# A change to a kernel

A Trainium2 kernel in raw Bass. Each change is traced through the code before it is run; then its result is given, and at the end why.

## The inputs

The reference program's inputs, by name, type and shape:

~~~text
x: float32 [32, 64, 1024]
cond_128: float32 [32, 128]
fside_S_0: float32 [64]
L0_cond_W0: float32 [128, 128]
L0_cond_b0: float32 [128]
L0_cond_W1: float32 [128, 128]
L0_cond_b1: float32 [128]
L0_cond_W2: float32 [128, 8]
L0_cond_b2: float32 [8]
L0_cond_weight: float32 [8, 64, 64, 1]
L0_cond_bias_k: float32 [8, 64]
L0_ffn_gate_w: float32 [1024, 8]
L0_ffn_expert_w: float32 [8, 1024, 1024]
L1_cond_weight: float32 [64, 16, 9]
L1_cond_c_weight: float32 [64, 128]
L1_ffn_weight: float32 [1024, 1024]
L1_ffn_lora_A: float32 [8, 1024, 16]
L1_ffn_lora_B: float32 [8, 16, 1024]
L1_ffn_gw1: float32 [32, 1024]
L1_ffn_gb1: float32 [32]
L1_ffn_ln_gamma: float32 [32]
L1_ffn_ln_beta: float32 [32]
L1_ffn_gw2: float32 [8, 32]
L1_ffn_gb2: float32 [8]
~~~

## The kernel

This version passes the check below. Parts that the changes do not touch are left out, as marked.

~~~python
from contextlib import ExitStack
import numpy as np
import concourse.bass as bass
from concourse import mybir
ALU = mybir.AluOpType
ACT = mybir.ActivationFunctionType
AX = mybir.AxisListType
F32 = mybir.dt.float32
F32R = mybir.dt.float32r
I32 = mybir.dt.int32
U32 = mybir.dt.uint32
P = 128
B, CH, H = 32, 64, 1024
N = B * CH
NT = N // P
E = 8
K8 = 8
SLOTS = 2 * NT + E - 1
HC = H // P
HALF = H // 2
R = 16
HG = 4 * E
TAPS, PAD = 9, 4
PH = 4
CP = P // PH
CQ = CH // CP
WINS = (TAPS - 1 + PH - 1) // PH + 1
MW = (H + 2 * PAD) // PH
MC = H // PH // P
CAPACITY = int(3.0 * N / E)
ALPHA = 1.0 / R
TQ = NT * P // HALF
TG = NT // TQ
LN_EPS = 1e-5
CREDIT, DMA_CREDIT = 1, 16
G1W = E * R + HG
def columns(widths):
    at, out = 0, {}
    for name, w in widths:
        out[name] = (at, at + w)
        at += w
    return out, at
CA, CA_W = columns([("emb", B), ("w0", P), ("w1", P), ("w2", K8), ("b0", 1), ("b1", 1), ("b2", K8),
                    ("gate", HC * E), ("kern", K8 * CH), ("kbias", K8), ("ident", P), ("tri", P),
                    ("ones", P), ("iota", P), ("thr", NT - 1), ("cw", CH), ("fside", CH), ("tok", NT)])
CB, CB_W = columns([("gb1", HG), ("gamma", HG), ("beta", HG), ("gb2", E), ("gw2", E * HG)])
class Chain:
    def __init__(self, eng, sem, base=0):
        self.eng, self.sem, self.base, self.n = eng, sem, base, 0
    def add(self, ins):
        ins.then_inc(self.sem, 1)
        self.n += 1
        return self.n
    def wait(self, n=None):
        self.eng.wait_ge(self.sem, self.base + (self.n if n is None else n))
    def link(self, ins):
        self.add(ins)
        self.wait()
def build(nc, x, x_t, consts_a, consts_b, expert_w, conv_w, down_w, lora_b, out):
    ctx = ExitStack()
    with ctx:
        def sb(name, shape, dt=F32):
            return ctx.enter_context(nc.sbuf_tensor(name, shape, dt))
        def sem(name):
            return ctx.enter_context(nc.semaphore(name))
        def dram(name, shape, dt=F32):
            return nc.dram_tensor(name, shape, dt, kind="Internal").ap()
        c0_d = dram("c0_scratch", [N, H])
        y_d = dram("y_scratch", [(SLOTS + 1) * P, H])
        CTX_BANKS = (2, 3, 6, 7)
        bank = [ctx.enter_context(nc.psum_tensor(f"bank{i}", [P, 512], F32)) for i in range(8)]
        ca = sb("ca", [P, CA_W])
        cb = sb("cb", [P, CB_W])
        conv_sb = sb("conv_sb", [P, WINS, CQ, P])
        down_sb = sb("down_sb", [P, HC, G1W])
        lora_sb = sb("lora_sb", [P, H])
        def c(name, rows=P):
            a, b = CA[name]
            return ca[0:rows, a:b]
        def d(name):
            a, b = CB[name]
            return cb[:, a:b]
        with nc.sbuf_tensor("weights_1", [P, 2, HC, H], F32R) as weights_1:
            pass
        res = sb("res", [P, NT, H])
# ... lines 86 to 94 left out
        work = sb("work", [P, 8 * H])
        def row(i, n=1):
            return work[:, i * H:(i + n) * H]
        x_sb = [[row(0), row(1)], [res[:, 0, :], res[:, 1, :]]]
        xt_sb = [[row(2), row(3)], [res[:, 2, :], res[:, 3, :]]]
        c0_sb = [row(4), row(5)]
        raw0 = row(6)
        oh_lo = row(7)[:, 0:4 * P].rearrange("p (m n) -> p m n", m=4)
        oh_hi = row(7)[:, 4 * P:8 * P].rearrange("p (m n) -> p m n", m=4)
        raw = [row(i) for i in range(4)]
        yo = row(6)
        xg = row(7)
        yg = [row(0, 2).rearrange("p (k n) -> p k n", k=2),
              row(2, 2).rearrange("p (k n) -> p k n", k=2)]
        c1 = row(4).rearrange("p (c m) -> p c m", c=HC)
        down_all = row(6, 2).rearrange("p (t n) -> p t n", t=NT)
        x1p = sb("x1p", [P, 2, CQ, MW])
        ctxb = sb("ctxb", [P, B, CH])
        warm = sb("warm", [P, 2])
        h0 = sb("h0", [P, B])
        h1 = sb("h1", [P, B])
        at_l = sb("at_l", [B, K8])
        at_m = sb("at_m", [B, 1])
        at_n = sb("at_n", [B, 1])
# ... lines 119 to 167 left out
        sd = sb("sd", [P, 1])
        rs = sb("rs", [P, 1])
        hn = sb("hn", [P, HG])
        hp = scratch[:, :].rearrange("p (e h) -> p e h", h=HG)
        gl = sb("gl", [P, E])
        gt = sb("gt", [P, E])
        mx2 = sb("mx2", [P, 8])
        ix2 = sb("ix2", [P, 8], U32)
        ixf2 = sb("ixf2", [P, 2])
        mx2_all = sb("mx2_all", [P, NT, 2])
        oh_all = row(5)[:, 4 * P:4 * P + 2 * NT * E].rearrange("p (t k e) -> p t k e", t=NT, k=2)
        acc2 = sb("acc2", [P, 2 * E])
        allow = sb("allow", [P, 2 * E])
        g2 = sb("g2", [P, NT, 2])
        w2_all = row(5)[:, 6 * P:6 * P + NT * E].rearrange("p (t e) -> p t e", e=E)
        up_hi, up_lo = w_hi[0][:, 0:2, 0:HALF], w_lo[0][:, 0:2, 0:HALF]
        twt_hi, twt_lo = w_hi[0][:, 2:2 + TQ, 0:HALF], w_lo[0][:, 2:2 + TQ, 0:HALF]
        s_apart = sem("s_apart")
        s_const = sem("s_const")
        s_x = [[sem(f"s_x_{p}_{j}") for j in range(2)] for p in range(2)]
        s_xt = [[sem(f"s_xt_{p}_{j}") for j in range(2)] for p in range(2)]
        s_raw0 = sem("s_raw0")
        s_raw = [sem(f"s_raw_{j}") for j in range(4)]
        s_hi = sem("s_hi")
        s_lo = sem("s_lo")
# ... lines 193 to 196 left out
        s_init = sem("s_init")
# ... lines 198 to 210 left out
        s_cst = [sem(f"s_cst_{j}") for j in range(2)]
# ... lines 212 to 239 left out
        s_y0 = sem("s_y0")
        s_y1 = sem("s_y1")
        s_pad = sem("s_pad")
        s_pall = sem("s_pall")
        s_pc = sem("s_pc")
        s_yg = [sem(f"s_yg_{j}") for j in range(2)]
        s_xr = [sem(f"s_xr_{j}") for j in range(2)]
        s_chC = sem("s_chC")
        s_x1 = sem("s_x1")
        s_rel = sem("s_rel")
        s_cv = sem("s_cv")
        s_c1 = sem("s_c1")
        s_ch = sem("s_ch")
        s_cl = sem("s_cl")
        s_g1 = sem("s_g1")
        s_g1e = sem("s_g1e")
        s_ve = sem("s_ve")
        s_sd = sem("s_sd")
        s_m0 = sem("s_m0")
# ... lines 259 to 265 left out
        s_ex2 = sem("s_ex2")
        s_tw = sem("s_tw")
        s_twt = sem("s_twt")
        s_th = sem("s_th")
        s_tl = sem("s_tl")
        s_uh = sem("s_uh")
        s_ul = sem("s_ul")
        s_up = sem("s_up")
        s_fin = sem("s_fin")
        s_out = sem("s_out")
        tile_rows = lambda t: bass.ds(t * P, P)
        block = ctx.enter_context(nc.Block())
        def slots(eng, body):
            with eng.Fori(0, E // 2) as pair:
                for odd in range(2):
                    e = pair * 2 + odd
                    first = eng.value_load(cum[0:1, bass.ds(e, 1)], min_val=0, max_val=SLOTS)
                    count = eng.value_load(cnt[0:1, bass.ds(e, 1)], min_val=1, max_val=NT)
                    body(first, 0, e, odd, True)
                    with eng.Fori(1, count) as t:
                        body(first + t, t, e, odd, False)
        def wait_apart(eng, sem_, value):
            eng.wait_ge(sem_, value)
            eng.sem_inc(s_apart, 1)
        @block.sync
        def _(sp):
            for credited in (s_y0, s_y1, s_cst[0], s_cst[1]):
                sp.sem_inc(credited, DMA_CREDIT)
            for credited in (s_e0, s_e1, s_tb, s_g1e, s_me0, s_me1, s_a2):
                sp.sem_inc(credited, CREDIT)
            sp.dma_start(ca[:, :], consts_a).then_inc(s_const, 16)
            def load_x(rows, p, j):
                sp.dma_start(x_sb[p][j], x[rows, :]).then_inc(s_x[p][j], 16)
            def load_xt(rows, p, j):
                sp.dma_start(xt_sb[p][j], x_t[rows, :]).then_inc(s_xt[p][j], 16)
            def load_raw0(k):
                sp.dma_start(raw0, expert_w[0, k, :, :].rearrange("o p n -> p (o n)")).then_inc(s_raw0, 16)
            for p in range(2):
                for j in range(2):
# ... lines 305 to 307 left out
                if p == 0:
                    load_raw0(bass.ds(0, 1))
            def phase_a(it, p, row0, ahead, nxt):
                if ahead is not None:
                    sp.wait_ge(s_g, it + 1)
                    for j in range(2):
                        load_xt(bass.ds(ahead[j], P), p, j)
                for j in range(2):
# ... lines 316 to 318 left out
                    sp.wait_ge(s_cev[j], 2 * (it + 1))
                    sp.dma_start(c0_d[bass.ds(row0[j], P), :], c0_sb[j]).then_inc(s_cst[j], 16)
                if nxt is not None:
                    sp.wait_ge(s_lo, it + 1)
# ... lines 323 to 329 left out
            for p in range(2):
                it = NT // 2 - 2 + p
                phase_a(it, p, [(it * 2 + j) * P for j in range(2)], None, bass.ds(it + 1, 1) if p == 0 else None)
            def load_raw(e, half):
                for k in range(HC // 2):
                    sp.dma_start(raw[k], expert_w[e, half * (HC // 2) + k, :, :].rearrange("o p n -> p (o n)")).then_inc(s_raw[k], 16)
            for j in range(2):
                sp.wait_ge(s_c[j], NT // 2)
            sp.wait_ge(s_xg, 16)
            load_raw(bass.ds(1, 1), 0)
            for j in range(2):
                sp.wait_ge(s_cst[j], 16 * (NT // 2) + DMA_CREDIT)
            sp.wait_ge(s_cum, 1)
            def store0(g, rows):
                sp.wait_ge(s_e0, g + 1 + CREDIT)
                sp.dma_start(y_d[rows, 0:HALF], yo[:, 0:HALF]).then_inc(s_y0, 16)
            def store1(g, rows):
                sp.wait_ge(s_e1, g + 1 + CREDIT)
                sp.dma_start(y_d[rows, HALF:H], yo[:, HALF:H]).then_inc(s_y1, 16)
            def expert(e, last):
                first = sp.value_load(cum[0:1, bass.ds(e, 1)], min_val=0, max_val=SLOTS - 1)
# ... lines 351 to 368 left out
            with sp.Fori(sp.value_load(cum[0:1, E:E + 1], min_val=E, max_val=SLOTS), SLOTS + 1) as g:
                sp.dma_start(y_d[bass.ds(sp.snap(g * P), P), :], c0_sb[0]).then_inc(s_rest, 16)
            sp.dma_start(cb[:, :], consts_b).then_inc(s_late, 16)
            sp.dma_start(conv_sb[:, :, :, :], conv_w).then_inc(s_late, 16)
            sp.dma_start(down_sb[:, :, :], down_w).then_inc(s_late, 16)
            sp.dma_start(lora_sb[:, :], lora_b).then_inc(s_late, 16)
            with sp.Fori(1, E - 1) as e:
                expert(e, False)
            with sp.Fori(E - 1, E) as e:
                expert(e, True)
            total = sp.value_load(cum[0:1, E:E + 1], min_val=E, max_val=SLOTS)
            unused = sp.value_load(cnt[0:1, E:E + 1], min_val=1, max_val=SLOTS + 1)
            wait_apart(sp, s_rest, unused * 16)
            sp.wait_ge(s_h1, total)
            def load_res(t, at, j):
                sp.dma_start(res[:, bass.ds(at, 1), :].rearrange("p o n -> p (o n)"), x[bass.ds(t, P), :]).then_inc(s_xr[j], 16)
            for j in range(2):
                load_res(j * P, j, j)
            with sp.Fori(1, NT // 2) as i:
                at = [[sp.snap((i * 2 + j) * P), sp.snap(i * 2 + j)] for j in range(2)]
                for j in range(2):
                    sp.wait_ge(s_xr[j], i * 16)
                    load_res(at[j][0], at[j][1], j)
            with sp.Fori(0, NT) as t:
                rows = bass.ds(sp.snap(t * P), P)
                at = sp.snap(t * 1)
                sp.wait_ge(s_fin, (t + 1) * 2)
                sp.dma_start(out[rows, :], res[:, bass.ds(at, 1), :].rearrange("p o n -> p (o n)")).then_inc(s_out, 16)
            sp.wait_ge(s_out, 16 * NT)
        @block.gpsimd
        def _(pool):
            for j in range(2):
                pool.memset(bd[j][:, :], 0.0).then_inc(s_init, 1)
            for a in (0, MW - 1):
                pool.memset(x1p[:, :, :, a:a + 1], 0.0).then_inc(s_pad, 1)
            pool.memset(acc[:, :], 0.0).then_inc(s_init, 1)
            pool.memset(acc2[:, :], 0.0).then_inc(s_init, 1)
            pool.memset(cumf[:, 0:1], 0.0).then_inc(s_init, 1)
            def rest0(it):
                wait_apart(pool, s_hi, it + 1)
                at = bass.ds(it, 1)
                pool.tensor_tensor(w_lo[0][:, at, :].rearrange("p o n -> p (o n)"), raw0,
                                   w_hi[0][:, at, :].rearrange("p o n -> p (o n)").bitcast(F32), ALU.subtract).then_inc(s_lo, 1)
            with pool.Fori(0, NT // 2) as it:
                rest0(it)
            pool.wait_ge(s_ids, 1)
            for j in range(2):
                pool.wait_ge(s_cst[j], 16 * (NT // 2) + DMA_CREDIT)
            def gather():
                pool.indirect_dma_start(xg, None, c0_d, bass.IndirectOffsetOnAxis(ap=idx[:, 0:1], axis=0)).then_inc(s_xg, 16)
            pool.tensor_copy(idx[:, :], idx_all[:, 0:1]).then_inc(s_idx, 1)
            pool.wait_ge(s_idx, 1)
            gather()
            pool.wait_ge(s_xg, 16)
            pool.wait_ge(s_cum, 1)
            def fetch_slots(e, start):
                first = pool.value_load(cum[0:1, bass.ds(e, 1)], min_val=0, max_val=SLOTS)
                count = pool.value_load(cnt[0:1, bass.ds(e, 1)], min_val=1, max_val=NT)
                with pool.Fori(start, count) as t:
                    g = first + t
                    pool.tensor_copy(idx[:, :], idx_all[:, bass.ds(pool.snap(e * NT + t), 1)]).then_inc(s_idx, 1)
                    wait_apart(pool, s_idx, g + 1)
                    wait_apart(pool, s_tb, g + CREDIT)
                    gather()
                    wait_apart(pool, s_xg, (g + 1) * 16)
            with pool.Fori(0, 1) as e:
                fetch_slots(e, 1)
            with pool.Fori(1, E) as e:
                fetch_slots(e, 0)
            total = pool.value_load(cum[0:1, E:E + 1], min_val=E, max_val=SLOTS)
            wait_apart(pool, s_tb, total + CREDIT)
            gather()
            pool.wait_ge(s_pall, 1)
            pool.wait_ge(s_lo, (E + 1) * HC)
            wait_apart(pool, s_y0, total * 16 + DMA_CREDIT)
            wait_apart(pool, s_y1, total * 16 + DMA_CREDIT)
            def fetch(t, j, it):
                pool.tensor_copy(pos_c[j][:, :], pos_all[:, bass.ds(t * 2, 2)]).then_inc(s_pc, 1)
                wait_apart(pool, s_pc, t + 1)
                for k in range(2):
                    pool.indirect_dma_start(yg[j][:, k, :], None, y_d,
                                            bass.IndirectOffsetOnAxis(ap=pos_c[j][:, k:k + 1], axis=0)).then_inc(s_yg[j], 16)
            fetch(0, 0, 0)
            fetch(1, 1, 0)
            with pool.Fori(1, NT // 2) as i:
                for j in range(2):
                    wait_apart(pool, s_x1, i * 2 + j - 1)
                    fetch(i * 2 + j, j, i)
        @block.scalar
        def _(act):
            act.wait_ge(s_init, 5)
            act.activation(warm[:, 0:1], acc[:, 0:1], ACT.Gelu)
            act.wait_ge(s_const, 16)
# ... lines 462 to 468 left out
            def spread(j, it):
                act.wait_ge(s_agg, it + 1)
                act.activation(bd[j][0:CH, 0:CH], agg[0:CH, j, :], ACT.Copy).then_inc(s_bd[j], 1)
                act.activation(bd[j][CH:P, CH:P], agg[CH:P, j, :], ACT.Copy).then_inc(s_bd[j], 1)
            for j in range(2):
                spread(j, 0)
            def phase_a(it, last):
                act.wait_ge(s_raw0, (it + 1) * 16)
                act.activation(w_hi[0][:, bass.ds(it, 1), :].rearrange("p o n -> p (o n)"), raw0, ACT.Copy).then_inc(s_hi, 1)
                for j in range(2):
                    act.wait_ge(s_c[j], it + 1)
                    if not last:
                        spread(j, it + 1)
                    act.wait_ge(s_cst[j], it * 16 + DMA_CREDIT)
                    for h in range(2):
                        act.activation(c0_sb[j][:, h * HALF:(h + 1) * HALF], bank[2 * j + h][:, :], ACT.Identity,
                                       bias=aggb[:, bass.ds(it * 2 + j, 1)]).then_inc(s_cev[j], 1)
# ... lines 486 to 488 left out
            def round_a(g):
                act.wait_ge(s_ta, g + 1)
                act.wait_ge(s_fa, g)
                act.activation(l_hi[:, 0:4, :], bank[2][:, :].rearrange("p (c m) -> p c m", c=4), ACT.Copy).then_inc(s_ha, 1)
            def round_b(g):
                act.wait_ge(s_tb, g + 1 + CREDIT)
                act.wait_ge(s_h1, g)
                act.activation(l_hi[:, 4:8, :], bank[3][:, :].rearrange("p (c m) -> p c m", c=4), ACT.Copy).then_inc(s_hb, 1)
            def round_w(e, odd, half):
                for k in range(HC // 2):
                    act.wait_ge(s_raw[k], e * 32 + (half + 1) * 16)
                    act.activation(w_hi[1 - odd][:, half * (HC // 2) + k, :], raw[k], ACT.Copy).then_inc(s_hi, 1)
            round_a(0)
            round_b(0)
# ... lines 503 to 505 left out
            def slot(g, t, e, odd, first):
                if first:
                    round_w(e, odd, 0)
                act.wait_ge(s_h0, g + 1)
                act.wait_ge(s_y0, g * 16 + DMA_CREDIT)
                act.activation(yo[:, 0:HALF], bank[0][:, :], ACT.Copy).then_inc(s_e0, 1)
                round_a(g + 1)
                round_b(g + 1)
                act.wait_ge(s_y1, g * 16 + DMA_CREDIT)
                act.activation(yo[:, HALF:H], bank[1][:, :], ACT.Copy).then_inc(s_e1, 1)
                if first:
                    round_w(e, odd, 1)
            slots(act, slot)
            act.wait_ge(s_pad, 2)
            def rearrange(t, free, parts=(0, 1)):
                act.wait_ge(s_x1, t + 1)
                if free is not None:
                    act.wait_ge(s_cv, free)
                for b in parts:
                    for u in range(CQ):
                        a = b * CH + u * CP
                        rows = res[a:a + CP, bass.ds(t, 1), :].rearrange("p o (m q) -> p (o m) q", q=PH)
                        for q in range(PH):
                            act.activation(x1p[q * CP:(q + 1) * CP, b, u, 1:MW - 1], rows[:, :, q], ACT.Copy).then_inc(s_rel, 1)
            def round_c(t):
                act.wait_ge(s_c1, (t + 1) * 2)
                act.wait_ge(s_m1, t)
                for h in range(2):
                    act.activation(l_hi[:, h * 4:(h + 1) * 4, :], c1[:, h * 4:(h + 1) * 4, :], ACT.Copy).then_inc(s_ch, 1)
            def root(t):
                act.wait_ge(s_ve, t + 1)
                act.activation(sd[:, :], ve[:, :], ACT.Sqrt).then_inc(s_sd, 1)
            rearrange(0, None, (0,))
            rearrange(1, 2)
            round_c(0)
            root(0)
            rearrange(2, 4)
            with act.Fori(1, NT - 2) as t:
                round_c(t)
                root(t)
                rearrange(t + 2, (t + 2) * 2)
            for t in range(NT - 2, NT):
                round_c(t)
                root(t)
            act.wait_ge(s_d2, 1)
            act.activation(we[:, :], wd[:, :], ACT.Exp).then_inc(s_ex2, 1)
            act.wait_ge(s_m0, NT)
            for h in range(2):
                act.activation(up_hi[:, h, :], lora_sb[:, h * HALF:(h + 1) * HALF], ACT.Copy).then_inc(s_uh, 1)
            for q in range(TQ):
                act.wait_ge(s_twt, q + 1)
                act.activation(twt_hi[:, q, :], bank[4 + q][:, :], ACT.Copy).then_inc(s_th, 1)
        @block.vector
        def _(dve):
# ... lines 560 to 567 left out
            ch.link(dve.tensor_reduce(at_m[:, :], at_l[:, :], AX.X, ALU.max))
            dve.tensor_scalar(at_n[:, :], at_m[:, :], -1.0, None, ALU.mult).then_inc(s_sm, 1)
            dve.wait_ge(s_act0, 3)
            ch.link(dve.reciprocal(at_r[:, :], at_s[:, :]))
# ... lines 572 to 582 left out
            kern = c("kern").rearrange("p (k o) -> p k o", k=K8)
            def aggregate(ch, it, free):
                if free is not None:
                    for j in range(2):
                        dve.wait_ge(s_bd[j], free)
                w = attp[:, bass.ds(it * 2 * K8, 2 * K8)].rearrange("p (j k) -> p j k", j=2)
                ch.link(dve.tensor_tensor(prod, kern.unsqueeze(1).to_broadcast([P, 2, K8, CH]),
                                          w.unsqueeze(3).to_broadcast([P, 2, K8, CH]), ALU.mult))
                dve.tensor_reduce(agg[:, :, :], prod.rearrange("p j k o -> p j o k"), AX.X, ALU.add).then_inc(s_agg, 1)
# ... lines 592 to 595 left out
            def take_gate(it):
                dve.wait_ge(s_g, it + 1)
                dve.wait_ge(s_l, it)
                dve.tensor_copy(g_sb[:, :], bank[4][:, 0:2 * E]).then_inc(s_gev, 1)
# ... lines 600 to 614 left out
            def one_hot(it, first):
                if not first:
                    dve.wait_ge(s_list, it)
                for m in range(4):
                    dve.tensor_scalar(oh_lo[:, m, :], c("iota"), lo_f[:, m:m + 1], None, ALU.is_equal)
                    ins = dve.tensor_scalar(oh_hi[:, m, :], c("iota"), hi_f[:, m:m + 1],
                                            c("tok")[:, bass.ds(it * 2 + m // 2, 1)], ALU.is_equal, ALU.mult)
                ins.then_inc(s_hot, 1)
# ... lines 623 to 642 left out
            LA = 23
# ... lines 644 to 678 left out
            def rest_a(g):
                dve.wait_ge(s_ha, g + 1)
                dve.tensor_tensor(l_lo[:, 0:4, :], bank[2][:, :].rearrange("p (c m) -> p c m", c=4),
                                  l_hi[:, 0:4, :].bitcast(F32), ALU.subtract).then_inc(s_la, 1)
            def rest_b(g):
                dve.wait_ge(s_hb, g + 1)
                dve.tensor_tensor(l_lo[:, 4:8, :], bank[3][:, :].rearrange("p (c m) -> p c m", c=4),
                                  l_hi[:, 4:8, :].bitcast(F32), ALU.subtract).then_inc(s_lb, 1)
# ... lines 687 to 699 left out
            def rest_w(e, odd, half):
                for k in range(HC // 2):
                    at = half * (HC // 2) + k
                    dve.wait_ge(s_hi, e * HC + (HC + at + 1))
                    dve.tensor_tensor(w_lo[1 - odd][:, at, :], raw[k], w_hi[1 - odd][:, at, :].bitcast(F32),
                                      ALU.subtract).then_inc(s_lo, 1)
            def slot(g, t, e, odd, first):
                if first:
                    rest_w(e, odd, 0)
                rest_a(g + 1)
                rest_b(g + 1)
                if first:
                    rest_w(e, odd, 1)
            dve.wait_ge(s_lo, HC)
            slots(dve, slot)
            dve.wait_ge(s_late, 64)
            dve.wait_ge(s_xr[0], 16)
            dve.tensor_tensor(ctxx, c("ident", B)[:, 0:B].unsqueeze(2).to_broadcast([B, B, CH]),
                              ctx0[:, :].unsqueeze(1).to_broadcast([B, B, CH]), ALU.mult).then_inc(s_cxx, 1)
            def take_context():
                dve.wait_ge(s_cxb, 1)
                ctx4 = ctxb[:, :, :].rearrange("p (q n) o -> p q n o", q=4)
                for q in range(4):
                    dve.tensor_tensor(ctx4[:, q], bank[CTX_BANKS[q]][:, :].rearrange("p (n o) -> p n o", o=CH),
                                      c("fside").unsqueeze(1).to_broadcast([P, B // 4, CH]), ALU.add).then_inc(s_cx, 1)
                dve.wait_ge(s_cx, 4)
            LC = 15
            def combine(ch, t, j, it):
                dve.wait_ge(s_yg[j], (it + 1) * 32)
                dve.wait_ge(s_xr[j], (it + 1) * 16)
                rows = res[:, bass.ds(t, 1), :].rearrange("p o n -> p (o n)")
                w2 = w_all[:, bass.ds(t, 1), :].rearrange("p o k -> p (o k)")
                ch.link(dve.scalar_tensor_tensor(rows, yg[j][:, 0, :], w2[:, 0:1], rows, ALU.mult, ALU.add))
                dve.scalar_tensor_tensor(rows, yg[j][:, 1, :], w2[:, 1:2], rows, ALU.mult, ALU.add).then_inc(s_x1, 1)
            def take_conv(t):
                out4 = c1.rearrange("p k (b u o) -> p b u k o", b=2, u=CQ)
                for b in range(2):
                    dve.wait_ge(s_cv, t * 2 + b + 1)
                    if b == 0 and not isinstance(t, int):
                        dve.wait_ge(s_cl, t * 2)
                    add = ctxb[:, bass.ds(t * 2 + b, 1), :].rearrange("p n (u o) -> p (n u) o", u=CQ)
                    ps = bank[4 + b][:, :].rearrange("p (u k o) -> p u k o", u=CQ, k=HC)
                    dve.tensor_tensor(out4[:, b], ps, add.unsqueeze(2).to_broadcast([P, CQ, HC, CP]), ALU.add).then_inc(s_c1, 1)
            def rest_c(t):
                for h in range(2):
                    dve.wait_ge(s_ch, t * 2 + h + 1)
                    dve.tensor_tensor(l_lo[:, h * 4:(h + 1) * 4, :], c1[:, h * 4:(h + 1) * 4, :],
                                      l_hi[:, h * 4:(h + 1) * 4, :].bitcast(F32), ALU.subtract).then_inc(s_cl, 1)
            def gate(ch, t):
# ... lines 749 to 755 left out
                ch.link(dve.bn_aggr(mv[:, :], st[:, :]))
                dve.tensor_scalar(ve[:, :], mv[:, 1:2], LN_EPS, None, ALU.add).then_inc(s_ve, 1)
                dve.wait_ge(s_sd, t + 1)
                ch.link(dve.reciprocal(rs[:, :], sd[:, :]))
# ... lines 760 to 776 left out
                dve.tensor_tensor(acc2v, acc2v, ohv, ALU.add).then_inc(s_a2, 1)
            def take_main(t):
                rows = res[:, bass.ds(t, 1), :].rearrange("p o n -> p (o n)")
                for h, (s, done) in enumerate(((s_m0, s_me0), (s_m1, s_me1))):
                    dve.wait_ge(s, t + 1)
                    half = rows[:, h * HALF:(h + 1) * HALF]
                    dve.tensor_tensor(half, bank[h][:, :], half, ALU.add).then_inc(done, 1)
            ch = Chain(dve, s_chC)
            combine(ch, 0, 0, 0)
            dve.wait_ge(s_pad, 2)
            dve.wait_ge(s_x1, 1)
            for u in range(CQ):
                a = CH + u * CP
                for q in range(PH):
                    dve.tensor_copy(x1p[q * CP:(q + 1) * CP, 1, u, 1:MW - 1],
                                    res[a:a + CP, 0, :].rearrange("p (m q) -> p m q", q=PH)[:, :, q]).then_inc(s_rel, 1)
            combine(ch, 1, 1, 0)
            take_context()
            take_conv(0)
            with dve.Fori(0, NT // 2 - 1) as i:
                ch = Chain(dve, s_chC, i * (2 * LC) + 2)
                for j in range(2):
                    t = i * 2 + j
                    rest_c(t)
                    combine(ch, t + 2, j, i + 1)
# ... lines 802 to 812 left out
            ch = Chain(dve, s_chD)
            dve.tensor_tensor(wd[:, :], mx2_all[:, :, 1], mx2_all[:, :, 0], ALU.subtract).then_inc(s_d2, 1)
            dve.wait_ge(s_ex2, 1)
            ch.link(dve.tensor_scalar(ws[:, :], we[:, :], 1.0, None, ALU.add))
# ... lines 817 to 826 left out
            for q in range(TQ):
                rows = down_all[:, q * TG:(q + 1) * TG, :].rearrange("p t (e r) -> p (t e) r", r=R)
                w = w2_all[:, q * TG:(q + 1) * TG, :].rearrange("p t e -> p (t e)").unsqueeze(2).to_broadcast([P, TG * E, R])
                dve.scalar_tensor_tensor(rows, rows, ALPHA, w, ALU.mult, ALU.mult).then_inc(s_tw, 1)
            for h in range(2):
                dve.wait_ge(s_uh, h + 1)
                dve.tensor_tensor(up_lo[:, h, :], lora_sb[:, h * HALF:(h + 1) * HALF], up_hi[:, h, :].bitcast(F32),
                                  ALU.subtract).then_inc(s_ul, 1)
            take_main(NT - 1)
            for q in range(TQ):
                dve.wait_ge(s_th, q + 1)
                dve.tensor_tensor(twt_lo[:, q, :], bank[4 + q][:, :], twt_hi[:, q, :].bitcast(F32),
                                  ALU.subtract).then_inc(s_tl, 1)
            with dve.Fori(0, NT // 2) as i:
                for j in range(2):
                    t = i * 2 + j
                    rows = res[:, bass.ds(t, 1), :].rearrange("p o n -> p (o n)")
                    for h in range(2):
                        dve.wait_ge(s_up, t * 2 + h + 1)
                        half = rows[:, h * HALF:(h + 1) * HALF]
                        dve.tensor_tensor(half, bank[2 * (1 - j) + h][:, :], half, ALU.add).then_inc(s_fin, 1)
        @block.tensor
        def _(pe):
            ones = c("ones")
            ident = c("ident")
            gatec = c("gate").rearrange("p (c e) -> p c e", c=HC)
            pe.wait_ge(s_const, 16)
            pe.matmul(bank[0][:, 0:B], c("w0"), c("emb"), start=True, stop=True).then_inc(s_pe0, 1)
            for k in range(HC):
                mm = pe.matmul(bank[2][:, 0:E], ones, gatec[:, k, :], start=(k == 0), stop=(k == HC - 1))
            mm.then_inc(s_pe0, 1)
            pe.matmul(bank[3][0:B, 0:CH], c("emb"), c("cw"), start=True, stop=True).then_inc(s_pe0, 1)
            def gate_products(it, i, p, first, tiles=(0, 1)):
                if not first:
                    pe.wait_ge(s_gev, it)
                for j in tiles:
                    pe.wait_ge(s_xt[p][j], (i + 1) * 16)
                    for k in range(HC):
                        mm = pe.matmul(bank[4][:, j * E:(j + 1) * E], xt_sb[p][j][:, k * P:(k + 1) * P], gatec[:, k, :],
                                       start=(k == 0), stop=(k == HC - 1))
                if 1 in tiles:
                    mm.then_inc(s_g, 1)
# ... lines 869 to 878 left out
            def ranks(it):
                pe.wait_ge(s_m, it + 1)
                pe.matmul(bank[6][:, 0:2 * E], c("tri"), msk[:, :, :].rearrange("p j e -> p (j e)"), start=True, stop=False)
                pe.matmul(bank[6][:, 0:2 * E], ones, pre[:, :, :].rearrange("p j e -> p (j e)"),
                          start=False, stop=True).then_inc(s_r, 1)
            def lists(it, first, last):
                pe.wait_ge(s_hot, it + 1)
                for m in range(4):
                    mm = pe.matmul(bank[7][:, 0:P], oh_lo[:, m, :], oh_hi[:, m, :], start=(first and m == 0), stop=(last and m == 3))
                mm.then_inc(s_list, 1)
# ... lines 889 to 917 left out
            def transposes(g):
                pe.wait_ge(s_xg, (g + 1) * 16)
                for half, (bk, s) in enumerate(((2, s_ta), (3, s_tb))):
                    for k in range(4):
                        at = half * 4 + k
                        mm = pe.transpose(bank[bk][:, k * P:(k + 1) * P], xg[:, at * P:(at + 1) * P], ident)
                    mm.then_inc(s, 1)
            transposes(0)
            pe.wait_ge(s_cum, 1)
            def product(k, to, wh, wl, cols):
                for n, (a, b) in enumerate(((l_lo, wh), (l_hi, wh), (l_hi, wl))):
                    mm = pe.matmul(to[:, :], a[:, k, :], b[:, k, cols * HALF:(cols + 1) * HALF],
                                   start=(k == 0 and n == 0), stop=(k == HC - 1 and n == 2))
                return mm
# ... lines 932 to 958 left out
            mm.then_inc(s_cxb, 1)
            def conv(t, rel, free):
                pe.wait_ge(s_rel, rel)
                if free is not None:
                    pe.wait_ge(s_c1, free)
                for b in range(2):
                    for u in range(CQ):
                        for m in range(MC):
                            at = (u * MC + m) * P
                            for k in range(WINS):
                                mm = pe.matmul(bank[4 + b][:, at:at + P], x1p[:, b, u, m * P + k:(m + 1) * P + k],
                                               conv_sb[:, k, u, :], start=(k == 0), stop=(k == WINS - 1))
                    mm.then_inc(s_cv, 1)
            def down(t):
                pe.wait_ge(s_c1, (t + 1) * 2)
                pe.wait_ge(s_g1e, t + CREDIT)
                for k in range(HC):
                    mm = pe.matmul(bank[2][:, 0:G1W], c1[:, k, :], down_sb[:, k, :], start=(k == 0), stop=(k == HC - 1))
                mm.then_inc(s_g1, 1)
            def main(t, last=False):
                for h, (s, done) in enumerate(((s_m0, s_me0), (s_m1, s_me1))):
                    if last and h == 1:
                        pe.wait_ge(s_a2, NT + CREDIT)
                        pe.matmul(bank[2][:, 0:2 * E], ones, acc2[:, :], start=True, stop=True).then_inc(s_t2, 1)
                    pe.wait_ge(done, t + CREDIT)
                    for k in range(HC):
                        if h == 0 and k % 4 == 0:
                            pe.wait_ge(s_cl, t * 2 + k // 4 + 1)
                        mm = product(k, bank[h], w_hi[0], w_lo[0], h)
                    mm.then_inc(s, 1)
            conv(0, 16, None)
            pe.wait_ge(s_cx, 4)
            with pe.Fori(0, NT - 1) as t:
                down(t)
                conv(t + 1, (t + 2) * 16, (t + 1) * 2)
                main(t)
            down(NT - 1)
            main(NT - 1, True)
            for q in range(TQ):
                pe.wait_ge(s_tw, q + 1)
                for t in range(q * TG, (q + 1) * TG):
                    mm = pe.transpose(bank[4 + q][:, (t % TG) * P:(t % TG + 1) * P], down_all[:, t, :], ident)
                mm.then_inc(s_twt, 1)
            pe.wait_ge(s_ul, 2)
            for t in range(NT):
                q, at = t // TG, (t % TG) * P
                if t % TG == 0:
                    pe.wait_ge(s_tl, q + 1)
                if t == 1:
                    pe.wait_ge(s_me1, NT + CREDIT)
                if t >= 2:
                    pe.wait_ge(s_fin, (t - 1) * 2)
                for h in range(2):
                    for n, (a, b) in enumerate(((twt_lo, up_hi), (twt_hi, up_hi), (twt_hi, up_lo))):
                        mm = pe.matmul(bank[2 * (1 - t % 2) + h][:, :], a[:, q, at:at + P], b[:, h, :], start=(n == 0), stop=(n == 2))
                    mm.then_inc(s_up, 1)
INPUTS = ["x", "x_t", "consts_a", "consts_b", "expert_w", "conv_w", "down_w", "lora_b"]
def lay_out(i):
    f = np.float32
    a = np.zeros((P, CA_W), f)
    b = np.zeros((P, CB_W), f)
    def put(to, where, name, v):
        lo, hi = where[name]
        to[:, lo:hi] = np.reshape(v, (-1, hi - lo)) if np.ndim(v) else v
    put(a, CA, "emb", i["cond_128"].T)
    put(a, CA, "w0", i["L0_cond_W0"])
    put(a, CA, "w1", i["L0_cond_W1"])
    put(a, CA, "w2", i["L0_cond_W2"])
    put(a, CA, "b0", i["L0_cond_b0"][:, None])
    put(a, CA, "b1", i["L0_cond_b1"][:, None])
    put(a, CA, "b2", np.broadcast_to(i["L0_cond_b2"], (P, K8)))
    put(a, CA, "gate", i["L0_ffn_gate_w"].reshape(HC, P, E).transpose(1, 0, 2).reshape(P, -1))
    kern = i["L0_cond_weight"][..., 0].transpose(2, 0, 1).reshape(CH, -1)
    put(a, CA, "kern", np.concatenate([kern, kern]))
    put(a, CA, "kbias", np.concatenate([i["L0_cond_bias_k"].T] * 2))
    put(a, CA, "ident", np.eye(P, dtype=f))
    put(a, CA, "tri", np.triu(np.ones((P, P), f), 1))
    put(a, CA, "ones", np.ones((P, P), f))
    put(a, CA, "iota", np.broadcast_to(np.arange(P, dtype=f), (P, P)))
    put(a, CA, "thr", np.broadcast_to(np.arange(1, NT, dtype=f) * P, (P, NT - 1)))
    put(a, CA, "cw", i["L1_cond_c_weight"].T)
    put(a, CA, "fside", np.broadcast_to(i["fside_S_0"], (P, CH)))
    put(a, CA, "tok", np.arange(NT, dtype=f)[None, :] * P + np.arange(P, dtype=f)[:, None])
    put(b, CB, "gb1", np.broadcast_to(i["L1_ffn_gb1"], (P, HG)))
    put(b, CB, "gamma", np.broadcast_to(i["L1_ffn_ln_gamma"], (P, HG)))
    put(b, CB, "beta", np.broadcast_to(i["L1_ffn_ln_beta"], (P, HG)))
    put(b, CB, "gb2", np.broadcast_to(i["L1_ffn_gb2"], (P, E)))
    put(b, CB, "gw2", np.broadcast_to(i["L1_ffn_gw2"].reshape(-1), (P, E * HG)))
    w = i["L1_cond_weight"]
    per = w.shape[1]
    conv = np.zeros((PH, CP, WINS, CQ, PH, CP), f)
    for qi in range(PH):
        for qo in range(PH):
            for k in range(WINS):
                tap = PH * k + qi - qo
                if 0 <= tap < TAPS:
                    for g in range(CH // per):
                        u, at = divmod(g * per, CP)
                        s = slice(at, at + per)
                        conv[qi, s, k, u, qo, s] = w[g * per:(g + 1) * per, :, tap].T
    def by_phase(m):
        return m.reshape(MC, P, PH, -1).transpose(1, 0, 2, 3).reshape(P, HC, -1)
    down = np.concatenate([by_phase(i["L1_ffn_lora_A"].transpose(1, 0, 2).reshape(H, E * R)),
                           by_phase(i["L1_ffn_gw1"].T)], axis=2)
    x = i["x"].reshape(N, H)
    return {
        "x": x,
        "x_t": x.reshape(NT, P, HC, P).transpose(0, 3, 2, 1).reshape(NT * P, H),
        "consts_a": a,
        "consts_b": b,
        "expert_w": np.concatenate([i["L0_ffn_expert_w"].reshape(E, HC, P, H),
                                    by_phase(i["L1_ffn_weight"].T).transpose(1, 0, 2)[None]]),
        "conv_w": conv.reshape(P, WINS, CQ, P),
        "down_w": down,
        "lora_b": i["L1_ffn_lora_B"].reshape(E * R, H),
    }
def kernel(**inputs):
    import concourse.bacc as bacc
    from concourse.bass_utils import run_bass_kernel_spmd
    nc = bacc.Bacc("TRN2", target_bir_lowering=False, num_devices=1)
    laid = lay_out({k: np.asarray(v) for k, v in inputs.items()})
    arrays, args = {}, []
    for name in INPUTS:
        a = np.ascontiguousarray(laid[name])
        arrays[f"in_{name}"] = a
        args.append(nc.dram_tensor(f"in_{name}", a.shape, mybir.dt.from_np(a.dtype), kind="ExternalInput").ap())
    out = nc.dram_tensor("out_0", (N, H), F32, kind="ExternalOutput").ap()
# ... lines 1086 to 1089 left out
~~~

## The check

Each version is built for the chip and then run in the instruction-level simulator with its race detector on. The run must end, and the outputs must be finite and agree with the reference within bounds. A version can fail by a data race, a semaphore race, a deadlock, NaN or inf, wrong values, a read of memory that it has not written, or a refusal by the build. The simulator fills memory that was never written with NaN and refuses most reads of bytes that still belong to an earlier tile.

## Change 1, to the kernel above

~~~diff
--- before.py
+++ after.py
@@ -21,7 +21,7 @@
 R = 16
 HG = 4 * E
 TAPS, PAD = 9, 4
-PH = 4
+PH = 8
 CP = P // PH
 CQ = CH // CP
 WINS = (TAPS - 1 + PH - 1) // PH + 1
@@ -29,6 +29,7 @@
 MC = H // PH // P
 CAPACITY = int(3.0 * N / E)
 ALPHA = 1.0 / R
+RING = 4
 TQ = NT * P // HALF
 TG = NT // TQ
 LN_EPS = 1e-5
@@ -56,7 +57,7 @@
     def link(self, ins):
         self.add(ins)
         self.wait()
-def build(nc, x, x_t, consts_a, consts_b, expert_w, conv_w, down_w, lora_b, out):
+def build(nc, x, x_t, x_ph, consts_a, consts_b, expert_w, conv_w, down_w, lora_b, out):
     ctx = ExitStack()
     with ctx:
         def sb(name, shape, dt=F32):
@@ -66,6 +67,7 @@
         def dram(name, shape, dt=F32):
             return nc.dram_tensor(name, shape, dt, kind="Internal").ap()
         c0_d = dram("c0_scratch", [N, H])
+        x1_d = dram("x1_scratch", [N, H])
         y_d = dram("y_scratch", [(SLOTS + 1) * P, H])
         CTX_BANKS = (2, 3, 6, 7)
         bank = [ctx.enter_context(nc.psum_tensor(f"bank{i}", [P, 512], F32)) for i in range(8)]
@@ -106,6 +108,7 @@
         xg = row(7)
         yg = [row(0, 2).rearrange("p (k n) -> p k n", k=2),
               row(2, 2).rearrange("p (k n) -> p k n", k=2)]
+        ring = [row(j) for j in range(RING)]
         c1 = row(4).rearrange("p (c m) -> p c m", c=HC)
         down_all = row(6, 2).rearrange("p (t n) -> p t n", t=NT)
         x1p = sb("x1p", [P, 2, CQ, MW])
@@ -174,11 +177,11 @@
         mx2 = sb("mx2", [P, 8])
         ix2 = sb("ix2", [P, 8], U32)
         ixf2 = sb("ixf2", [P, 2])
-        mx2_all = sb("mx2_all", [P, NT, 2])
+        mx2_all = row(5)[:, 2 * NT:4 * NT].rearrange("p (t k) -> p t k", k=2)
         oh_all = row(5)[:, 4 * P:4 * P + 2 * NT * E].rearrange("p (t k e) -> p t k e", t=NT, k=2)
         acc2 = sb("acc2", [P, 2 * E])
         allow = sb("allow", [P, 2 * E])
-        g2 = sb("g2", [P, NT, 2])
+        g2 = row(5)[:, 0:2 * NT].rearrange("p (t k) -> p t k", k=2)
         w2_all = row(5)[:, 6 * P:6 * P + NT * E].rearrange("p (t e) -> p t e", e=E)
         up_hi, up_lo = w_hi[0][:, 0:2, 0:HALF], w_lo[0][:, 0:2, 0:HALF]
         twt_hi, twt_lo = w_hi[0][:, 2:2 + TQ, 0:HALF], w_lo[0][:, 2:2 + TQ, 0:HALF]
@@ -246,6 +249,7 @@
         s_xr = [sem(f"s_xr_{j}") for j in range(2)]
         s_chC = sem("s_chC")
         s_x1 = sem("s_x1")
+        s_x1d = sem("s_x1d")
         s_rel = sem("s_rel")
         s_cv = sem("s_cv")
         s_c1 = sem("s_c1")
@@ -272,7 +276,7 @@
         s_ul = sem("s_ul")
         s_up = sem("s_up")
         s_fin = sem("s_fin")
-        s_out = sem("s_out")
+        s_out = [sem(f"s_out_{j}") for j in range(RING)]
         tile_rows = lambda t: bass.ds(t * P, P)
         block = ctx.enter_context(nc.Block())
         def slots(eng, body):
@@ -289,7 +293,7 @@
             eng.sem_inc(s_apart, 1)
         @block.sync
         def _(sp):
-            for credited in (s_y0, s_y1, s_cst[0], s_cst[1]):
+            for credited in (s_y0, s_y1, s_cst[0], s_cst[1], *s_out):
                 sp.sem_inc(credited, DMA_CREDIT)
             for credited in (s_e0, s_e1, s_tb, s_g1e, s_me0, s_me1, s_a2):
                 sp.sem_inc(credited, CREDIT)
@@ -381,29 +385,54 @@
             wait_apart(sp, s_rest, unused * 16)
             sp.wait_ge(s_h1, total)
             def load_res(t, at, j):
-                sp.dma_start(res[:, bass.ds(at, 1), :].rearrange("p o n -> p (o n)"), x[bass.ds(t, P), :]).then_inc(s_xr[j], 16)
+                sp.dma_start(res[:, bass.ds(at, 1), :].rearrange("p o n -> p (o n)"), x_ph[bass.ds(t, P), :]).then_inc(s_xr[j], 16)
+            def rearrange(t0, at, x1, stored, free):
+                rows = bass.ds(t0, P)
+                sp.wait_ge(s_x1, x1)
+                sp.dma_start(x1_d[rows, :], res[:, bass.ds(at, 1), :].rearrange("p o n -> p (o n)")).then_inc(s_x1d, 16)
+                sp.wait_ge(s_x1d, stored)
+                if free is not None:
+                    sp.wait_ge(s_cv, free)
+                by_phase = x1_d[rows, :].rearrange("(u c) (q w) -> q c u w", c=CP, q=PH)
+                for q in range(PH):
+                    a = q // (PH // 2)
+                    sp.dma_start(x1p[q * CP:(q + 1) * CP, :, :, a:a + MW - 1].rearrange("c b u w -> c (b u) w"),
+                                 by_phase[q]).then_inc(s_rel, 16)
             for j in range(2):
                 load_res(j * P, j, j)
-            with sp.Fori(1, NT // 2) as i:
-                at = [[sp.snap((i * 2 + j) * P), sp.snap(i * 2 + j)] for j in range(2)]
-                for j in range(2):
-                    sp.wait_ge(s_xr[j], i * 16)
-                    load_res(at[j][0], at[j][1], j)
-            with sp.Fori(0, NT) as t:
-                rows = bass.ds(sp.snap(t * P), P)
-                at = sp.snap(t * 1)
-                sp.wait_ge(s_fin, (t + 1) * 2)
-                sp.dma_start(out[rows, :], res[:, bass.ds(at, 1), :].rearrange("p o n -> p (o n)")).then_inc(s_out, 16)
-            sp.wait_ge(s_out, 16 * NT)
+            rearrange(0, 0, 1, 16, None)
+            load_res(2 * P, 2, 0)
+            rearrange(P, 1, 2, 32, 2)
+            load_res(3 * P, 3, 1)
+            with sp.Fori(1, NT // 2 - 1) as i:
+                t0 = [sp.snap((i * 2 + j) * P) for j in range(2)]
+                at = [sp.snap(i * 2 + j) for j in range(2)]
+                counts = [[sp.snap(i * 2 + j + 1), sp.snap((i * 2 + j + 1) * 16), sp.snap((i * 2 + j) * 2)] for j in range(2)]
+                ahead = [(sp.snap((i * 2 + j + 2) * P), sp.snap(i * 2 + j + 2)) for j in range(2)]
+                for j in range(2):
+                    sp.wait_ge(s_xr[j], (i + 1) * 16)
+                    load_res(ahead[j][0], ahead[j][1], j)
+                    rearrange(t0[j], at[j], *counts[j])
+            for t in range(NT - 2, NT):
+                rearrange(t * P, t, t + 1, (t + 1) * 16, t * 2)
+            with sp.Fori(0, NT // RING) as i:
+                rows = [bass.ds(sp.snap((i * RING + j) * P), P) for j in range(RING)]
+                for j in range(RING):
+                    sp.wait_ge(s_fin, (i * RING + j) * 2 + 2)
+                    sp.dma_start(out[rows[j], :], ring[j]).then_inc(s_out[j], 16)
+            for j in range(RING):
+                sp.wait_ge(s_out[j], 16 * (NT // RING) + DMA_CREDIT)
         @block.gpsimd
         def _(pool):
             for j in range(2):
                 pool.memset(bd[j][:, :], 0.0).then_inc(s_init, 1)
-            for a in (0, MW - 1):
-                pool.memset(x1p[:, :, :, a:a + 1], 0.0).then_inc(s_pad, 1)
             pool.memset(acc[:, :], 0.0).then_inc(s_init, 1)
             pool.memset(acc2[:, :], 0.0).then_inc(s_init, 1)
             pool.memset(cumf[:, 0:1], 0.0).then_inc(s_init, 1)
+            pool.wait_ge(s_init, 5)
+            pool.memset(x1p[0:P // 2, :, :, MW - 1:MW], 0.0).then_inc(s_pad, 1)
+            pool.wait_ge(s_pad, 1)
+            pool.memset(x1p[P // 2:P, :, :, 0:1], 0.0).then_inc(s_pad, 1)
             def rest0(it):
                 wait_apart(pool, s_hi, it + 1)
                 at = bass.ds(it, 1)
@@ -516,17 +545,6 @@
                 if first:
                     round_w(e, odd, 1)
             slots(act, slot)
-            act.wait_ge(s_pad, 2)
-            def rearrange(t, free, parts=(0, 1)):
-                act.wait_ge(s_x1, t + 1)
-                if free is not None:
-                    act.wait_ge(s_cv, free)
-                for b in parts:
-                    for u in range(CQ):
-                        a = b * CH + u * CP
-                        rows = res[a:a + CP, bass.ds(t, 1), :].rearrange("p o (m q) -> p (o m) q", q=PH)
-                        for q in range(PH):
-                            act.activation(x1p[q * CP:(q + 1) * CP, b, u, 1:MW - 1], rows[:, :, q], ACT.Copy).then_inc(s_rel, 1)
             def round_c(t):
                 act.wait_ge(s_c1, (t + 1) * 2)
                 act.wait_ge(s_m1, t)
@@ -535,16 +553,9 @@
             def root(t):
                 act.wait_ge(s_ve, t + 1)
                 act.activation(sd[:, :], ve[:, :], ACT.Sqrt).then_inc(s_sd, 1)
-            rearrange(0, None, (0,))
-            rearrange(1, 2)
             round_c(0)
             root(0)
-            rearrange(2, 4)
-            with act.Fori(1, NT - 2) as t:
-                round_c(t)
-                root(t)
-                rearrange(t + 2, (t + 2) * 2)
-            for t in range(NT - 2, NT):
+            with act.Fori(1, NT) as t:
                 round_c(t)
                 root(t)
             act.wait_ge(s_d2, 1)
@@ -783,13 +794,6 @@
                     dve.tensor_tensor(half, bank[h][:, :], half, ALU.add).then_inc(done, 1)
             ch = Chain(dve, s_chC)
             combine(ch, 0, 0, 0)
-            dve.wait_ge(s_pad, 2)
-            dve.wait_ge(s_x1, 1)
-            for u in range(CQ):
-                a = CH + u * CP
-                for q in range(PH):
-                    dve.tensor_copy(x1p[q * CP:(q + 1) * CP, 1, u, 1:MW - 1],
-                                    res[a:a + CP, 0, :].rearrange("p (m q) -> p m q", q=PH)[:, :, q]).then_inc(s_rel, 1)
             combine(ch, 1, 1, 0)
             take_context()
             take_conv(0)
@@ -837,14 +841,17 @@
                 dve.wait_ge(s_th, q + 1)
                 dve.tensor_tensor(twt_lo[:, q, :], bank[4 + q][:, :], twt_hi[:, q, :].bitcast(F32),
                                   ALU.subtract).then_inc(s_tl, 1)
-            with dve.Fori(0, NT // 2) as i:
-                for j in range(2):
-                    t = i * 2 + j
-                    rows = res[:, bass.ds(t, 1), :].rearrange("p o n -> p (o n)")
+            with dve.Fori(0, NT // RING) as i:
+                for j in range(RING):
+                    t = i * RING + j
+                    rows = res[:, bass.ds(t, 1), :].rearrange("p o (q w) -> p (o w) q", q=PH)
+                    to = ring[j].rearrange("p (w q) -> p w q", q=PH)
+                    dve.wait_ge(s_out[j], i * 16 + DMA_CREDIT)
                     for h in range(2):
                         dve.wait_ge(s_up, t * 2 + h + 1)
-                        half = rows[:, h * HALF:(h + 1) * HALF]
-                        dve.tensor_tensor(half, bank[2 * (1 - j) + h][:, :], half, ALU.add).then_inc(s_fin, 1)
+                        w = slice(h * P // 2, (h + 1) * P // 2)
+                        dve.tensor_tensor(to[:, w, :], bank[2 * (1 - j % 2) + h][:, :].rearrange("p (w q) -> p w q", q=PH),
+                                          rows[:, w, :], ALU.add).then_inc(s_fin, 1)
         @block.tensor
         def _(pe):
             ones = c("ones")
@@ -986,11 +993,12 @@
                             pe.wait_ge(s_cl, t * 2 + k // 4 + 1)
                         mm = product(k, bank[h], w_hi[0], w_lo[0], h)
                     mm.then_inc(s, 1)
-            conv(0, 16, None)
+            pe.wait_ge(s_pad, 2)
+            conv(0, PH * 16, None)
             pe.wait_ge(s_cx, 4)
             with pe.Fori(0, NT - 1) as t:
                 down(t)
-                conv(t + 1, (t + 2) * 16, (t + 1) * 2)
+                conv(t + 1, (t + 2) * (PH * 16), (t + 1) * 2)
                 main(t)
             down(NT - 1)
             main(NT - 1, True)
@@ -1012,7 +1020,7 @@
                     for n, (a, b) in enumerate(((twt_lo, up_hi), (twt_hi, up_hi), (twt_hi, up_lo))):
                         mm = pe.matmul(bank[2 * (1 - t % 2) + h][:, :], a[:, q, at:at + P], b[:, h, :], start=(n == 0), stop=(n == 2))
                     mm.then_inc(s_up, 1)
-INPUTS = ["x", "x_t", "consts_a", "consts_b", "expert_w", "conv_w", "down_w", "lora_b"]
+INPUTS = ["x", "x_t", "x_ph", "consts_a", "consts_b", "expert_w", "conv_w", "down_w", "lora_b"]
 def lay_out(i):
     f = np.float32
     a = np.zeros((P, CA_W), f)
@@ -1050,12 +1058,14 @@
     for qi in range(PH):
         for qo in range(PH):
             for k in range(WINS):
-                tap = PH * k + qi - qo
+                tap = PH * k + (qi + PAD) % PH - qo
                 if 0 <= tap < TAPS:
                     for g in range(CH // per):
                         u, at = divmod(g * per, CP)
                         s = slice(at, at + per)
                         conv[qi, s, k, u, qo, s] = w[g * per:(g + 1) * per, :, tap].T
+    def to_phases(m):
+        return np.ascontiguousarray(m.reshape(*m.shape[:-1], P, PH).swapaxes(-1, -2)).reshape(m.shape)
     def by_phase(m):
         return m.reshape(MC, P, PH, -1).transpose(1, 0, 2, 3).reshape(P, HC, -1)
     down = np.concatenate([by_phase(i["L1_ffn_lora_A"].transpose(1, 0, 2).reshape(H, E * R)),
@@ -1066,8 +1076,9 @@
         "x_t": x.reshape(NT, P, HC, P).transpose(0, 3, 2, 1).reshape(NT * P, H),
         "consts_a": a,
         "consts_b": b,
-        "expert_w": np.concatenate([i["L0_ffn_expert_w"].reshape(E, HC, P, H),
-                                    by_phase(i["L1_ffn_weight"].T).transpose(1, 0, 2)[None]]),
+        "x_ph": to_phases(x),
+        "expert_w": to_phases(np.concatenate([i["L0_ffn_expert_w"].reshape(E, HC, P, H),
+                                              by_phase(i["L1_ffn_weight"].T).transpose(1, 0, 2)[None]])),
         "conv_w": conv.reshape(P, WINS, CQ, P),
         "down_w": down,
         "lora_b": i["L1_ffn_lora_B"].reshape(E * R, H),
~~~

### Trace

1. Hunks in order.
- `PH = 8`: CP=16, CQ=4, WINS=2, MW=129, MC=1. `RING = 4`.
- New input `x_ph`, new DRAM `x1_d`.
- `ring` = `row(0..3)`, the bytes of `yg`.
- `mx2_all`, `g2` move into `row(5)` columns 32:64 and 0:32.
- New `s_x1d`; `s_out` becomes four credited semaphores.
- SP: `load_res` from `x_ph`; `rearrange` by DMA through `x1_d` into `x1p` (`s_x1`, `s_x1d`, `s_cv`, `s_rel`); stores from `ring`.
- Pool: new pad memsets.
- ACT and DVE rearranges removed.
- DVE final add writes `ring`, banks 0-3.
- PE: `s_pad` wait, `s_rel` counts of 128.
- Host: taps, `to_phases`.

2. SBUF space. `x1p` goes from 2·2·258·4 = 4128 to 2·4·129·4 = 4128 bytes. `conv_sb` goes from 3·2·128·4 = 3072 to 2·4·128·4 = 4096, +1024. `mx2_all` and `g2` free 256. The net is +768 bytes; allocations in lines 86-94 and 119-167 are left out, so the total cannot be formed.

3. Convolution arithmetic. Output position 8w+qo needs input 8w+qo+tap−4. PE reads `x1p` column w+k, k in {0,1}. For q<4, a=0: column c holds window c, input 8(w+k)+qi, tap = 8k+qi+4−qo, equal to `(qi + PAD) % PH` form. For q≥4, a=1: column c holds window c−1, tap = 8k+qi−4−qo, and (qi+4)%8 = qi−4. Both agree. Pads: partitions 0:64 (q<4) column 128, partitions 64:128 column 0; the DMAs write 0:128 and 1:129, disjoint from the pads. PE waits `s_pad` 2 before the first read. The channel map: row u·16+c with u = b·4+u, matching `(b u)`. Groups of `per` channels must fit in CP=16; `per` is `w.shape[1]`, which is 16.

4. Layout downstream. Conv output lands at (u·MC+m)·128 + qo·16 + c, four u in 512 columns; `take_conv` reads `p (u k o)` with k=HC=8=qo, o=16. `c1` chunk k then has partition w and H index 8w+k, and `by_phase` with MC=1 gives [P, PH] in that order. `to_phases` permutes output columns of all expert weights and of the main weight, so `yg`, `res` and `take_main` share phase order. The final add reads `rows` as (w,q) from phase order and writes natural order alongside the un-permuted `lora_b` product. Values are consistent.

5. DMA operands. The destination keeps partitions in dim 0, 16 of them; b step 516 = 4·129, so `(b u)` merges. The source has contiguous runs of 128 floats. DVE final add has one PSUM input and one SBUF input, legal.

6. Ordering of `res` tile t. DVE `combine` increments `s_x1`; SP waits t+1, stores to `x1_d`, waits `s_x1d` (t+1)·16 with a single DMA in flight. `take_main(t)` rewrites the tile after `s_m0` t+1; `main(t)` follows `conv(t)`, which waited on `s_rel`, which follows the store. That chain closes it.

7. `s_rel`: eight DMAs share it. The Trainium skill, "DMA: Bandwidth & Descriptors", warns that DMAs in flight on one semaphore can fill each other's count. PE waits 128 for tile 0 and (t+2)·128 for tile t+1, the full sum of all DMAs issued. Can tile 1's DMAs add early? They follow `sp.wait_ge(s_cv, 2)`, raised only by `conv(0)`, after PE's wait. In the loop free = 2t: tile 2 waits 4, tile 15 waits 30, the end of `conv(t−1)`. This also protects `x1p` against overwrite.

8. `s_xr[j]`. Tile 0 gives `s_xr[0]` 16. `load_res(2*P, 2, 0)` has no own wait but follows `s_x1` ≥ 1, after `combine(0)` waited 16 and after the earlier `dve.wait_ge(s_xr[0], 16)`. Tile 3 follows `s_x1` ≥ 2, likewise. Loop trip i=1, j=0: SP waits `s_xr[0]` ≥ 32 (tile 2 landed) and issues tile 4. DVE's `combine` of tile 2 waits `s_xr[0]` ≥ 32. Is tile 4's increment ordered after that DVE wait? SP has seen only `s_x1` ≥ 2 here; `s_x1` ≥ 3 comes after the load. It is not ordered with DVE's wait, but it is issued only after the value 32 was fully reached by tiles 0 and 2, so the wait for 32 can only be first met by those two DMAs. The old `sp.wait_ge(s_xr[j], i * 16)` served the same purpose. Last trip i=6 loads tiles 14, 15 after 112; DVE needs 128 at it=7. Counts fit.

9. Deadlock? SP tile t needs `s_x1` t+1 and `conv(t−1)`. DVE trip: `rest_c(t)`, `combine(t+2)`; lines 802-812 are left out. `combine(t+2)` needs load t+2, issued before `rearrange(t)` in the loop and right after it for tiles 0 and 1. `conv(t+1)` needs `rearrange(t+1)`, needing `combine(t+1)`, done a step earlier, and `conv(t)`. SP's wait for `s_xr` depends only on its own DMA. Tiles 0,1, loop 2-13, tail 14,15 cover all. `take_context` needs PE work before `conv(0)`. No cycle is visible.

10. Ring. `yg` rows 0-3 are last read by `combine(15)` on DVE, whose `s_x1` reached SP, then `s_rel`, PE `conv(15)`, later `s_up`, which DVE waits before writing: ordered. Pool's gathers were awaited through `s_yg`. `s_out[j]`: credit 16; trip 0 waits 16, trip 1 waits 32 (store 0 landed), trip 3 waits 64; the final wait is 80. Each store is issued after `s_fin`, following DVE's wait. Is the SP credit ordered? It is the only increment that can meet 16. Bank parity `1 - j % 2` equals PE's `1 - t % 2`. `res` read versus `take_main(15)`'s second half: PE waits `s_me1` 17 at t==1, before `s_up` for tile 15. Tile 0's `take_main` is covered through `main(1)`'s waits.

11. `row(5)` aliases. As `c0_sb[1]` it was last read by the stores on `s_cst[1]`, awaited by SP and Pool before the expert phase; `s_rest` reads `c0_sb[0]` only. Columns 0:64 are disjoint from `oh_all` (512:768) and `w2_all` (768:896). The writers in `gate` are left out; DVE reaches them after `s_yg` waits from Pool.

12. Removed waits. ACT loses `s_pad`, `s_x1`, `s_cv`. `round_c(0)` writes `l_hi` after `s_c1` 2, downstream of `s_yg`, which Pool raised after `s_y1` at total, so expert matmuls are finished. `act.wait_ge(s_m1, 0)` is trivial. Pool's `wait_ge(s_init, 5)` counts five own memsets; the two pad memsets are separated by `s_pad` 1. DVE's removed `wait_ge(s_x1, 1)` guarded only the copies of tile 0; `combine(1)` touches other bytes. The chain base `+ 2` still matches two links.

13. Builder limits. SP gains about twelve snapped registers plus 20 dynamic DMAs per trip, and four semaphores; the Trainium skill does not say what the register budget is.

14. Weighing. No printed line shows a certain fault. Possible ones, in order of meeting: a build refusal over registers or 768 more bytes, then a semaphore report on `s_xr`. The riskiest new access is the DMA overwrite of `x1p`, closed by `sp.wait_ge(s_cv, free)` and PE's full `s_rel` count. The forecast is a pass.

Verdict before the run: it passes the check (chance of passing: 57 in 100).

### Result

The version failed with a data race.

~~~text
RaceCondition: Serialization hazard (Pool instruction with Q7 core 0 writing SBUF partitions 64-79 then Pool instruction with Q7 core 4 writing SBUF partitions 64-79): the earlier instruction is Pool instruction #11 and engine Pool is only synchronized with Pool instructions through #10 when the current instruction issues; two Q7 cores both reading, or both writing, the same 16 SBUF partitions at the same time can corrupt data and hang the Pool engine (seen on trn2 hardware). Make the Pool engine wait for the earlier instruction's completion before it issues the current one.
Earlier instruction:
I-824 :  PL Memset wait:S[s_pad]>=1 out=[dt.float32@x1p_set+66048:[[1032, 64], [129, 8]]] mode=Const constant=0  update:S[s_pad]++1
Current instruction:
I-834 :  PL TensorTensor out=[dt.float32r@weights_0_set:R[Pool_tmp_845][[16384, 128], [1, 1024]]] in=[dt.float32@work_set+6144:[[8192, 128], [1, 1024]], dt.float32@weights_0_set:R[Pool_tmp_839][[16384, 128], [1, 1024]]] op=AluOpType.subtract  update:S[s_lo]++1
~~~

## Trying a fix

The earlier instruction, I-824 (Pool instruction #11), is the second pad memset, on `x1p[P // 2:P, ...]`. It waits for `s_pad` 1 and raises it to 2. As its operand starts at partition 64, Q7 core 0 writes partitions 64-79. The current instruction, I-834, is the `tensor_tensor` in `rest0`, over 128 partitions from 0, where core 4 writes 64-79. Between them Pool waits only for `s_hi`, so it is synchronized through #10 alone. Step 12 checked the two memsets against each other, not against `rest0`. The change set this off by starting a pad operand at 64; the old ones covered all 128 partitions. Pool needs its own wait for `s_pad` 2 before `rest0`; PE's wait does not hold Pool. Straight after the memset, it runs once, outside the loop. No other printed Pool compute instruction starts above partition 0.

~~~diff
--- before.py
+++ after.py
@@ -434,4 +434,5 @@
             pool.wait_ge(s_pad, 1)
             pool.memset(x1p[P // 2:P, :, :, 0:1], 0.0).then_inc(s_pad, 1)
+            pool.wait_ge(s_pad, 2)
             def rest0(it):
                 wait_apart(pool, s_hi, it + 1)
~~~

Both increments of `s_pad` belong to the pad memsets, so a count of 2 means both are complete before `rest0` issues. The wait depends on Pool's own earlier work, adds no increment and no bytes, and cannot close a cycle. The remaining risk is a later fault that this early one hid, in the DMA path through `x1_d`, the ring or the phase layout. The counts of `s_xr`, `s_rel` and `s_out` recount well, so a pass is likely. Chance of passing: 84 in 100.

The patched version passed the check.

The run confirms that the wait for `s_pad` 2 removes the report and that no other fault fails this check; the patched version was not run on a chip. It cures the fault with a real completion wait and gives up only the overlap of the second pad memset with `rest0`. Swapping the two memsets, so that the one from partition 0 comes last, would likely do too; no run tested that.

## Why change 1 failed

Q7 cores are counted from the operand's start partition, so completion must separate two Pool instructions that both read, or both write, one group of 16 SBUF partitions through different cores, even where their bytes differ. The rule comes from the message, which reports corruption and hangs on trn2. The Trainium skill, "GPSIMD Engine Reference", agrees that consecutive Pool instructions are no barrier. Before the change the pad memsets and `rest0` all started at partition 0, so each group kept its core.

The trace in hindsight. Step 12 stopped short at a true sentence: "the two pad memsets are separated by `s_pad` 1." It never checked the neighbour after the second memset. Step 3 followed `s_pad` 2 only to PE's read. Step 14's "No printed line shows a certain fault" was false: the second pad memset and `rest0` are both printed, with no Pool wait for that memset between them.

The printed code hinted otherwise: `pool.wait_ge(s_init, 5)` and `pool.wait_ge(s_pad, 1)` stand between memsets whose bytes are disjoint, so they guard no data. They order the memset that starts at partition 64 after its predecessors, on one side only.

Step 14's list of possible faults left out the one that came. Those it named (registers, 768 bytes, `s_xr`) stand unchanged in the patched version and did not fail the check. For `s_xr` step 8's reasoning is enough: an increment ordered after those that a `wait_ge` counted is safe, even when it is not ordered after the wait.

To carry over. When a change makes a Pool compute instruction start at another partition than the Pool instructions before and after it, look for 16-partition groups that two of them both read, or both write, through different cores. Where there is one, check that Pool waits for the earlier instruction's completion before it issues the later, on both sides of the new instruction and even where the tensors differ.
